# A change to a kernel

A Trainium2 kernel in raw Bass. Each change is traced through the code before it is run; then its result is given, and at the end why.

## The kernel

This version passes the check below. Parts that the changes do not touch are left out, as marked.

~~~python
from contextlib import ExitStack
import concourse.bass as bass
from concourse import mybir
ALU = mybir.AluOpType
ACT = mybir.ActivationFunctionType
F32 = mybir.dt.float32
BF16 = mybir.dt.bfloat16
U8 = mybir.dt.uint8
I8 = mybir.dt.int8
U32 = mybir.dt.uint32
F8 = mybir.dt.float8e4
F8W = mybir.dt.float8e5
I32 = mybir.dt.int32
AXX = mybir.AxisListType.X
# ... lines 15 to 17 left out
NP = T * P
# ... lines 19 to 21 left out
E = 8
# ... lines 23 to 25 left out
RUN_TILES = 2 * T + E - 1
SLOT_TILES = RUN_TILES
# ... lines 28 to 30 left out
V_AT = MASK_AT + MASK_WORDS
# ... lines 32 to 50 left out
def program(nc, x_in, adjT, w0T, w0, r0, w1, w1T, uv1, proj_wT, bias1, proj_b1,
            gate0, gate_b0, m0w1, m0b1, m0w2, m0b2, gate1, gate_b1, ln_g1, ln_b1, m1w1, m1b1, m1w2, m1b2,
            qd, xd, xe, xs, out):
    ctx = ExitStack()
    with ctx:
        def sb(name, shape, dt=F32):
            return ctx.enter_context(nc.sbuf_tensor(name, shape, dt))
        def sem(name):
            held.append(nc.alloc_semaphore(name=name))
            return held[-1]
# ... lines 61 to 66 left out
        bank = [ctx.enter_context(nc.psum_tensor(f"bank{i}", [P, 512], F32)) for i in range(8)]
        X = sb("X", [P, T * D])
# ... lines 69 to 97 left out
        tile_no = sb("tile_no", [P, SLOT_TILES])
# ... lines 99 to 101 left out
        slot_row = sb("slot_row", [P, SLOT_TILES], I32)
        expert_of = sb("expert_of", [1, SLOT_TILES], I32)
        slot_w = sb("slot_w", [P, SLOT_TILES])
# ... lines 105 to 119 left out
        def constants_gpsimd(pool):
# ... lines 121 to 136 left out
            pool.iota(tile_no[:, :], [[1, SLOT_TILES]], base=0, channel_multiplier=0,
# ... lines 138 to 161 left out
        class Attention:
# ... lines 163 to 274 left out
            def back_load(self, eng, which):
                tiles = [T * c // self.BACK for c in range(self.BACK + 1)]
                to, of = ((X, xd), (words(V_AT, T * D), xe))[which]
# ... lines 278 to 281 left out
            def back_vector(self, v):
                tiles = [T * c // self.BACK for c in range(self.BACK + 1)]
                other = words(V_AT, T * D)
                for c in range(self.BACK):
                    a, b = tiles[c], tiles[c + 1]
                    v.wait_ge(self.x_back[c], 32)
                    v.tensor_tensor(X[:, a * D:b * D], X[:, a * D:b * D], other[:, a * D:b * D], ALU.add
# ... lines 289 to 307 left out
            def values_vector(self, v):
# ... lines 309 to 316 left out
                if H > 1:
                    v.memset(V.rearrange("p (c n) -> p c n", n=65)[:, :, 64:65], 1.0)
                    v.tensor_tensor(self.pbias[:, 0:D], self.pbias[:, 0:D], self.pbias[:, D:2 * D],
                                    ALU.add).then_inc(self.pb, 1)
# ... lines 321 to 324 left out
                def norm(i, s):
                    t = 2 * i + s
                    v.wait_ge(self.tp_ready[s], i + 1)
                    v.tensor_scalar(self.xn[s], X[:, at(t * D, D)], mv[:, at(t, 1)], rstd[:, at(t, 1)],
                                    ALU.subtract, ALU.mult).then_inc(self.xn_ready[s], 1)
                def keep(i, s):
# ... lines 331 to 333 left out
                    if H > 1:
                        v.tensor_copy(V[:, at(t * VW, VW)].rearrange("p (h n) -> p h n", n=65)[:, :, 0:64],
                                      vb[:, 0:D].rearrange("p (h n) -> p h n", n=64))
                        v.tensor_tensor(X[:, at(t * D, D)], X[:, at(t * D, D)], self.pbias[:, 0:D],
                                        ALU.add).then_inc(self.pb, 1)
                        v.wait_ge(self.pb, t + 2)
                        v.tensor_tensor(X[:, at(t * D, D)], bank[5 + s][:, 0:D], X[:, at(t * D, D)], ALU.add)
# ... lines 341 to 398 left out
            def reach_vector(self, v):
# ... lines 400 to 403 left out
                v.tensor_reduce(reach[:, 0:H], sj, AXX, ALU.max).then_inc(self.reach_part, 1)
                v.tensor_reduce(reach[:, H:2 * H], sj, AXX, ALU.min, negate=True).then_inc(self.reach_part, 1)
# ... lines 406 to 409 left out
                v.tensor_reduce(self.best[0:H2, :], bank[7][0:H2, 0:P], AXX, ALU.max).then_inc(self.reach_best, 1)
# ... lines 411 to 416 left out
            def bins_vector(self, v):
                L, H, B = self.L, self.L.H, self.L.B
                sj = s_all[:, 0:H * T].rearrange("p (h t) -> p h t", t=T)
                v.tensor_tensor(bin_w[:, 0:H], reach_all[:, 0:H], reach_all[:, H:2 * H], ALU.add
# ... lines 421 to 426 left out
                v.scalar_tensor_tensor(out=top_add[:, 0:H], in0=bin_w[:, 0:H], scalar=0.125, in1=s_min[:, 0:H],
                                       op0=ALU.mult, op1=ALU.add).then_inc(self.bin_steps, 1)
                v.wait_ge(const_ready, CONSTS)
                for h in range(H):
                    v.tensor_scalar(edges[:, h * B:(h + 1) * B], bin_no[:, 0:B], bin_w[:, h:h + 1], s_min[:, h:h + 1],
                                    ALU.mult, ALU.add).then_inc(self.edge_ready, 1)
# ... lines 433 to 435 left out
                for h in range(H):
                    v.tensor_tensor(above[:, h, :, :],
                                    sj[:, h, :].rearrange("p (t o) -> p t o", o=1).to_broadcast([P, T, B]),
                                    e3[:, h, :].rearrange("p (o b) -> p o b", o=1).to_broadcast([P, T, B]),
                                    ALU.is_ge).then_inc(self.above_ready, 1)
            def far_vector(self, v):
                H = self.L.H
                st = self.far_steps
                v.tensor_reduce(far[:, :], reach_all[:, 0:2 * H], AXX, ALU.max).then_inc(st, 1)
                v.tensor_tensor(edges[:, 0:H], reach_all[:, 0:H], reach_all[:, H:2 * H], ALU.add).then_inc(st, 1)
                v.wait_ge(st, 2)
                v.tensor_reduce(edges[:, H:H + 1], edges[:, 0:H], AXX, ALU.max).then_inc(st, 1)
# ... lines 448 to 515 left out
            def rows_vector(self, v):
# ... lines 517 to 528 left out
                for h in range(H):
                    v.tensor_reduce(f3[:, h, :], self.cpos.rearrange("p (t h b) -> p h t b", h=H, b=B)[:, h, :, :],
                                    AXX, ALU.add).then_inc(self.found_done, 1)
                v.wait_ge(self.found_done, H)
                for h in range(H):
                    v.tensor_scalar(m_row[:, h * T:(h + 1) * T], found[:, h * T:(h + 1) * T], bin_w[:, h:h + 1],
                                    top_add[:, h:h + 1], ALU.mult, ALU.add).then_inc(self.top_done, 1)
# ... lines 536 to 538 left out
                v.tensor_tensor(m, si, m, ALU.add).then_inc(self.m_steps, 1)
# ... lines 540 to 543 left out
                v.tensor_tensor(q_cols[:, 0:HT], si, found[:, 0:HT], ALU.subtract).then_inc(self.m_steps, 1)
                v.scalar_tensor_tensor(out=q_cols[:, HT:2 * HT], in0=si, scalar=SLOPE, in1=found[:, 0:HT],
                                       op0=ALU.mult, op1=ALU.subtract).then_inc(self.m_steps, 1)
# ... lines 547 to 594 left out
            def attend_vector(self, v):
                L, H, W = self.L, self.L.H, self.L.W
                def body(b, bp, r, nt):
# ... lines 598 to 626 left out
                    v.scalar_tensor_tensor(out=den[:, 0:nt * H], in0=den[:, 0:nt * H], scalar=0.0,
                                           in1=den[:, 0:nt * H], op0=ALU.is_equal, op1=ALU.add
# ... lines 629 to 632 left out
                    for n in range(nt):
                        t = b * self.nt + n
                        for h in range(H):
                            xh = X[:, at(t * D + h * 64, 64)]
                            last = v.scalar_tensor_tensor(out=xh, in0=bank[n][:, h * 65:h * 65 + 64],
                                                          scalar=rden[:, n * H + h:n * H + h + 1], in1=xh,
                                                          op0=ALU.mult, op1=ALU.add)
                    last.then_inc(self.acc_free, 1)
                    v.wait_ge(self.acc_free, b + 1 + 1)
                    v.sem_inc(self.rows_free[r], 1)
# ... lines 643 to 679 left out
            def single_vector(self, v):
# ... lines 681 to 703 left out
                def body(b, bp, r, nt, earlier_block=None):
# ... lines 705 to 719 left out
                    v.sem_inc(self.rows_free[r], 1)
# ... lines 721 to 751 left out
            def gelu_vector(self, v):
                with v.Fori(0, PAIRS) as i:
                    v.wait_ge(self.out_ready, i + 1)
                    xs = X[:, at(i * 2 * D, 2 * D)]
                    v.tensor_tensor(xs, xs, self.attn_out[:, at(i * 2 * D, 2 * D)], ALU.add
                                    ).then_inc(self.x_added, 1)
            def gelu_sync(self, sp):
                with sp.Fori(0, PAIRS) as i:
                    sp.wait_ge(self.x_added, i + 1)
                    sp.dma_start(xd[at(i * 2 * P, 2 * P), :].rearrange("(t p) d -> p t d", p=P),
# ... lines 762 to 764 left out
        class Signed:
# ... lines 766 to 769 left out
            STEPS = T // STEP
# ... lines 771 to 826 left out
            def sign_scalar(self, a):
# ... lines 828 to 834 left out
                for h in range(H):
                    def body(j, r, nt, h=h):
                        b = h * 7 + 2 * j + r
                        def step(st, chunks, slot):
                            c = 4 * st
                            a.wait_ge(self.neg_ready[slot], (b if slot == 2 else b * 3 + st // 2) + 1)
                            a.sem_inc(self.waited["a"], 1)
                            for q in range(chunks):
                                last = a.activation(self.sign[slot].bitcast(F8W)[:, q * W:q * W + nt * P],
                                                    self.row[r][:, 0:nt * P], ACT.Sigmoid, scale=STEEP,
                                                    bias=self.steep_sj[:, h * T + c + q:h * T + c + q + 1],
                                                    saturate=False)
                            last.then_inc(self.sign_ready[slot], 1)
# ... lines 848 to 852 left out
                        a.sem_inc(self.row_used[r], 1)
# ... lines 854 to 860 left out
            def part_scale(self, v, h, group, chunks):
                c0, nth, f, out_ = self.part_views(h, group, chunks)
                vals = V[:, at(c0 * VW, chunks * VW)].rearrange("p (c n) -> p c n", c=chunks)[
                    :, :, h * self.HC:(h + 1) * self.HC]
                v.wait_ge(self.parts_ready, nth + 1)
                for kind, e in enumerate((self.exp_sj, d_all)):
                    last = v.tensor_tensor(f[:, kind, :, :], vals,
                                           e[:, at(h * T + c0, chunks)].rearrange("p (c o) -> p c o", o=1)
                                           .to_broadcast([P, chunks, self.HC]), ALU.mult)
                last.then_inc(self.scale_steps, 1)
            def part_round(self, v, h, group, chunks, g):
                _, nth, f, out_ = self.part_views(h, group, chunks)
                v.wait_ge(self.scale_steps, nth * 4 + 2 * g + 1)
                v.tensor_copy(out_[:, :, :, g, :], f).then_inc(self.scale_steps, 1)
            def part_rest(self, v, h, group, chunks):
                _, nth, f, out_ = self.part_views(h, group, chunks)
                v.wait_ge(self.scale_steps, nth * 4 + 2)
                v.tensor_tensor(f, f, out_[:, :, :, 0, :], ALU.subtract).then_inc(self.scale_steps, 1)
            def part_low(self, v, h, group, chunks):
                _, nth, f, out_ = self.part_views(h, group, chunks)
                v.wait_ge(self.scale_steps, nth * 4 + 4)
                v.sem_inc(self.waited["dve"], 1)
                v.tensor_tensor(out_[:, :, :, 2, :], f, out_[:, :, :, 1, :], ALU.subtract).then_inc(self.parts_ready, 1)
# ... lines 884 to 889 left out
            def split_vector(self, v):
# ... lines 891 to 893 left out
                for h in range(H):
                    v.tensor_scalar(top[:, h * T:(h + 1) * T], si[:, h * T:(h + 1) * T], reach_all[:, h:h + 1], None,
                                    ALU.add).then_inc(st, 1)
# ... lines 897 to 900 left out
                v.tensor_tensor(q_cols[:, 0:HT], si, low, ALU.subtract).then_inc(st, 1)
                v.scalar_tensor_tensor(out=q_cols[:, HT:2 * HT], in0=si, scalar=SLOPE, in1=low, op0=ALU.mult,
                                       op1=ALU.subtract).then_inc(st, 1)
# ... lines 904 to 907 left out
                def step(b, k, c, chunks, nt, sslot, sn, slot, n_slot, nth):
                    w = nt * P // 4
                    def ring(t):
                        return t.bitcast(U32).rearrange("p (q w) -> p q w", w=W // 4)[:, 0:chunks, 0:w]
                    m = m32[:, at(c * NW, chunks * NW)].rearrange("p (q w) -> p q w", w=NW)[:, :, at(k * (W // 4), w)]
                    sg = ring(self.sign[sslot])
                    pos, neg = (ring(t) for t in self.split[slot])
                    v.wait_ge(self.sign_ready[sslot], sn + 1)
                    v.wait_ge(self.split_used[slot], n_slot + 1)
                    v.scalar_tensor_tensor(out=pos, in0=sg, scalar=1, in1=m, op0=ALU.logical_shift_left,
                                           op1=ALU.bitwise_and).then_inc(self.pos_ready, 1)
                    v.scalar_tensor_tensor(out=neg, in0=sg, scalar=0x08080808, in1=m, op0=ALU.bitwise_xor,
                                           op1=ALU.bitwise_and).then_inc(self.neg_ready[slot], 1)
# ... lines 921 to 923 left out
                def fold_sum(first, last, h, k, j, r, nt):
                    if first == 0:
                        v.wait_ge(self.split_used[2], h * 7 + k + 2)
                    for n in range(first, min(last, nt)):
                        done = v.tensor_reduce(self.sums[:, n * 2 * HC:(n + 1) * 2 * HC]
                                               .rearrange("p (k x) -> p k x", k=2),
                                               bank[r * NT + n][:, 0:6 * HC]
                                               .rearrange("p (k g x) -> p k x g", k=2, g=3), AXX, ALU.add)
                        if n == nt - 1:
                            done.then_inc(st_, 1)
                            v.wait_ge(st_, (h * 7 + k) * 7 + 1)
                            v.sem_inc(self.bank_free[r], 1)
                def fold_scale(h, k, j, r, nt):
                    ac = q_cols[:, 0:2 * H * T].rearrange("p (k q) -> p q k", k=2)[:, at(h * T + k * NT, nt), :]
                    v.tensor_tensor(sums4(nt), sums4(nt), ac.rearrange("p n (k o) -> p n k o", o=1)
                                    .to_broadcast([P, nt, 2, HC]), ALU.mult).then_inc(st_, 1)
                def fold_kinds(h, k, j, r, nt):
                    s4 = sums4(nt)
                    v.wait_ge(st_, (h * 7 + k) * 7 + 2)
                    v.tensor_tensor(s4[:, :, 0, :], s4[:, :, 0, :], s4[:, :, 1, :], ALU.add).then_inc(st_, 1)
                def fold_den(h, k, j, r, nt):
                    dn = sums4(nt)[:, :, 0, HC - 1]
                    v.wait_ge(st_, (h * 7 + k) * 7 + 3)
                    v.scalar_tensor_tensor(out=den[:, 0:nt], in0=dn, scalar=0.0, in1=dn, op0=ALU.is_equal,
                                           op1=ALU.add).then_inc(st_, 1)
# ... lines 949 to 951 left out
                def fold_norm(h, k, j, r, nt):
                    o = sums4(nt)[:, :, 0, 0:64]
                    v.wait_ge(st_, (h * 7 + k) * 7 + 5)
                    v.tensor_tensor(o, o, rden[:, 0:nt].rearrange("p (n o) -> p n o", o=1)
                                    .to_broadcast([P, nt, 64]), ALU.mult).then_inc(st_, 1)
                def fold_out(h, k, j, r, nt):
# ... lines 958 to 960 left out
                    v.tensor_tensor(xh, xh, sums4(nt)[:, :, 0, 0:64], ALU.add).then_inc(st_, 1)
                    v.wait_ge(st_, base + 7)
                    v.sem_inc(self.waited["dve"], 1)
# ... lines 964 to 1020 left out
            def products_tensor(self, pe):
                H, W, NT, KW = self.H, self.W, self.NT, self.KW
                with pe.Fori(0, H // 2) as hp:
                    for p in range(2):
                        h = 2 * hp + p
                        def body(j, r, nt):
# ... lines 1027 to 1029 left out
                            for st in range(self.STEPS + 1):
                                slot, nth = (st % 2, b * 3 + st // 2) if st < self.STEPS else (2, b)
                                pe.wait_ge(self.parts_ready, h * 7 + st + 2)
                                pe.wait_ge(self.pos_ready, b * 7 + st + 2)
                                pe.wait_ge(self.neg_ready[slot], nth + 2)
                                pe.sem_inc(self.waited["pe"], 1)
# ... lines 1036 to 1046 left out
        class Experts:
            def __init__(self, hidden, tag, weights_at, scratch_at, second_norm):
                self.HID, self.tag, self.second_norm = hidden, tag, second_norm
# ... lines 1050 to 1083 left out
                self.gate_b = words(k, E)
# ... lines 1085 to 1087 left out
                self.end = words(k, E)
# ... lines 1089 to 1091 left out
                self.tile_e = words(k, SLOT_TILES)
                k += SLOT_TILES
                self.xn = [words(k + s * D, D) for s in range(2)]
                self.fills = words(k, E * T)
                self.below = words(k, SLOT_TILES * E)
                k += 2 * D
                self.xt = [words(k + s * D, D) for s in range(2)]
                self.spare = words(k, SLOT_TILES)
# ... lines 1100 to 1116 left out
                if second_norm:
# ... lines 1118 to 1122 left out
                half, places, tiles_ = PAIRS * D, PAIRS * P, PAIRS * 2 * SLOT_TILES
# ... lines 1124 to 1147 left out
                self.sd_ready = sem(tag + "sd_ready")
                self.rstd_ready = sem(tag + "rstd_ready")
                self.x_spilled = sem(tag + "x_spilled")
                self.lg_done = sem(tag + "lg_done")
                self.route = sem(tag + "route")
                self.exps = sem(tag + "exps")
# ... lines 1154 to 1159 stand in the diff
                self.xn_stored = [sem(f"{tag}xn_stored{s}") for s in range(2)]
                self.ysum_ready = sem(tag + "ysum_ready")
                self.w1_loaded = [sem(f"{tag}w1_loaded{s}") for s in range(2)]
                self.b_loaded = sem(tag + "b_loaded")
                self.w2_loaded = sem(tag + "w2_loaded")
                self.x_scaled = sem(tag + "x_scaled")
                self.scales_ready = sem(tag + "scales_ready")
                self.lng_loaded = sem(tag + "lng_loaded")
# ... lines 1168 to 1181 left out
            def route_sync(self, sp, gate_w, gate_b, b1m, w2m, total, ln):
                sp.dma_start(self.gate.rearrange("p (k e) -> p k e", e=E),
                             gate_w.rearrange("(k p) e -> p k e", p=P)).then_inc(self.loaded, 16)
                sp.dma_start(self.gate_b, gate_b.partition_broadcast(P)).then_inc(self.loaded, 16)
                if self.second_norm:
                    sp.dma_start(self.ln_g, ln[0]).then_inc(self.lng_loaded, 16)
                    sp.dma_start(self.ln_b, ln[1]).then_inc(self.lng_loaded, 16)
                    sp.dma_start(total[0:NP, :].rearrange("(t p) d -> p t d", p=P),
                                 X[:, :].rearrange("p (t d) -> p t d", d=D)).then_inc(self.x_spilled, 16)
                def load_w2(parts):
                    n = w2m.shape[1] // 8
                    for g in parts:
                        sp.dma_start(self.W2[:, g * n:(g + 1) * n], w2m[:, g * n:(g + 1) * n]
                                     ).then_inc(self.w2_loaded, 16)
                load_w2(range(4))
                for g in range(2):
                    sp.wait_ge(self.x_scaled, (g + 1) * PAIRS)
                    sp.dma_start(xs[g * PAIRS * P:(g + 1) * PAIRS * P, :].rearrange("(t p) d -> p t d", p=P),
                                 X[:, g * PAIRS * D:(g + 1) * PAIRS * D].rearrange("p (t d) -> p t d", d=D)
                                 ).then_inc(self.xn_stored[g], 16)
                load_w2(range(4, 8))
                for g in range(2):
                    sp.wait_ge(self.xn_stored[g], 16)
                if self.second_norm:
                    sp.dma_start(self.b1, b1m).then_inc(self.b_loaded, 16)
                    sp.wait_ge(self.x_spilled, 16)
                    sp.wait_ge(self.lng_loaded, 32)
            def route_vector(self, v):
# ... lines 1210 to 1212 left out
                def step(ins):
                    n[0] += 1
                    ins.then_inc(r, 1)
                    v.wait_ge(r, n[0])
                scale = rstd[:, :]
                if self.second_norm:
# ... lines 1219 to 1221 left out
                    v.tensor_scalar(self.scale_x, self.scale_x, EPS, None, ALU.add).then_inc(self.var_ready, 1)
# ... lines 1223 to 1230 left out
                with v.Fori(0, PAIRS) as i:
                    for s in range(2):
                        t = 2 * i + s
                        v.wait_ge(self.tp_ready[s], i + 1)
                        v.tensor_scalar(self.xn[s], X[:, at(t * D, D)], mv[:, at(t, 1)], rstd[:, at(t, 1)],
                                        ALU.subtract, ALU.mult).then_inc(self.xn_ready[s], 1)
# ... lines 1237 to 1239 left out
                def spread(a):
                    return a.rearrange("p (t o) -> p t o", o=1).to_broadcast([P, T, E])
                def spread_t(a):
                    return a.rearrange("p (o e) -> p o e", o=1).to_broadcast([P, T, E])
                v.wait_ge(self.lg_done, T)
                v.wait_ge(self.loaded, 32)
                step(v.tensor_tensor(lg3, bank[2][:, 0:TE].rearrange("p (t e) -> p t e", e=E), spread_t(self.gate_b),
                                     ALU.add))
                for top, pick in ((self.top1, self.pick1), (self.top2, self.pick2)):
                    p3 = pick.rearrange("p (t e) -> p t e", e=E)
                    step(v.tensor_reduce(top, lg3, AXX, ALU.max))
                    step(v.tensor_tensor(w3, lg3, spread(top), ALU.is_equal))
                    step(v.tensor_tensor(w3, w3, spread_t(order8[:, :]), ALU.mult))
                    step(v.tensor_reduce(self.best, w3, AXX, ALU.max))
                    step(v.tensor_tensor(p3, w3, spread(self.best), ALU.is_equal))
                    if top is self.top1:
                        step(v.tensor_tensor(w3, lg3, spread(top), ALU.subtract))
                        v.tensor_copy(self.posx, self.work).then_inc(self.picked, 1)
                        step(v.scalar_tensor_tensor(out=self.logits, in0=pick, scalar=-3.0e38, in1=self.logits,
                                                    op0=ALU.mult, op1=ALU.add))
                v.tensor_tensor(self.e2, self.top2, self.top1, ALU.subtract).then_inc(self.picked, 1)
                v.tensor_tensor(self.routed, self.pick1, self.pick2, ALU.add).then_inc(self.picked, 1)
                v.wait_ge(self.exps, 2)
                if self.second_norm:
                    step(v.tensor_scalar(self.sums, self.e2, 1.0, None, ALU.add))
                else:
                    step(v.tensor_reduce(self.sums, self.posx.rearrange("p (t e) -> p t e", e=E), AXX, ALU.add))
# ... lines 1267 to 1272 left out
                for e in range(E):
                    last = v.tensor_tensor_scan(i3[:, e, :], ones_t[:, :], w3[:, :, e], 0.0, ALU.mult, ALU.add)
                step(last)
                f3 = self.fills.rearrange("p (e t) -> p e t", t=T)
                step(v.tensor_tensor(f3, i3[:, :, T - 1:T].to_broadcast([P, E, T]),
                                     fill_at[:, :].rearrange("p (o t) -> p o t", o=1).to_broadcast([P, E, T]),
                                     ALU.is_gt))
# ... lines 1280 to 1285 stand in the diff
                step(v.tensor_tensor(p3, p3, spread_t(self.base), ALU.add))
                step(v.tensor_tensor(self.posx, bank[3][:, 0:TE], self.posx, ALU.add))
                for k, pick in enumerate((self.pick1, self.pick2)):
                    step(v.tensor_tensor(self.work, self.posx, pick, ALU.mult))
                    step(v.tensor_reduce(self.best, w3, AXX, ALU.add))
                    step(v.tensor_copy(self.slot_i[:, k * T:(k + 1) * T], self.best))
# ... lines 1292 to 1295 left out
                G = SLOT_TILES
                v.wait_ge(self.places_ready, 1)
                for c in range(4):
                    q, b = slice(c * PAIRS, (c + 1) * PAIRS), c % 2
                    ids = row_id[:, c % 2 * PAIRS:(c % 2 + 1) * PAIRS]
                    def over(a, n):
                        return a.rearrange("p (q o) -> p q o", o=1).to_broadcast([P, PAIRS, n])
                    tiles_ = self.hot_tile[b].rearrange("p (q k g) -> p q k g", q=PAIRS, k=2)
                    v.wait_ge(self.hot_used[b], c // 2 + 1)
                    if c < 2:
                        v.wait_ge(self.xn_stored[b], 16)
                    v.tensor_tensor(self.hot_place[b].rearrange("p (q m) -> p q m", m=P),
                                    self.place_no.rearrange("p (o m) -> p o m", o=1).to_broadcast([P, PAIRS, P]),
                                    over(self.place_of[:, q], P), ALU.is_equal)
                    step(v.tensor_tensor(tiles_[:, :, 1, :],
                                         tile_no[:, :].rearrange("p (o g) -> p o g", o=1)
                                         .to_broadcast([P, PAIRS, G]),
                                         over(self.tile_of[:, q], G), ALU.is_equal))
# ... lines 1314 to 1334 stand in the diff
                    a.wait_ge(self.var_ready, 2)
                    a.activation(self.scale_x, self.scale_x, ACT.Sqrt).then_inc(self.sd_ready, 1)
                def turned(i):
                    for s in range(2):
                        a.wait_ge(self.tp_ready[s], i + 2)
                        a.copy(self.xt[s], bank[s][:, 0:D]).then_inc(self.xt_ready[s], 1)
                def scaled(i):
                    for s in range(2):
                        t = 2 * i + s
                        xv = X[:, at(t * D, D)]
                        a.activation(xv, xv, ACT.Identity, scale=self.scale_x[:, at(t, 1)],
                                     bias=self.shift_x[:, at(t, 1)]).then_inc(self.x_scaled, 1)
                with a.Fori(0, 3) as i:
                    turned(i)
                if self.second_norm:
                    a.wait_ge(self.x_spilled, 16)
                a.wait_ge(self.scales_ready, 1)
                with a.Fori(3, PAIRS) as i:
                    turned(i)
                    scaled(i - 3)
                with a.Fori(PAIRS - 3, PAIRS) as i:
                    scaled(i)
                a.wait_ge(self.picked, 3)
                a.activation(self.posx, self.posx, ACT.Exp).then_inc(self.exps, 1)
                a.activation(self.e2, self.e2, ACT.Exp).then_inc(self.exps, 1)
            def route_tensor(self, pe):
                pe.wait_ge(self.loaded, 32)
                def turn(i, s):
                    pe.wait_ge(self.xn_ready[s], i + 2)
                    pe.wait_ge(self.xt_ready[s], i + 1)
                    for k in range(KC):
                        last = pe.transpose(bank[s][:, k * P:(k + 1) * P], self.xn[s][:, k * P:(k + 1) * P],
                                            ident[:, :])
                    last.then_inc(self.tp_ready[s], 1)
                def logits_of(i, s):
                    pe.wait_ge(self.xt_ready[s], i + 2)
                    for k in range(KC):
                        last = pe.matmul(bank[2][:, at((2 * i + s) * E, E)], self.xt[s][:, k * P:(k + 1) * P],
                                         self.gate[:, k * E:(k + 1) * E], start=(k == 0), stop=(k == KC - 1))
                    last.then_inc(self.lg_done, 1)
                turn(0, 0)
                with pe.Fori(0, PAIRS - 1) as i:
                    for s in range(2):
                        turn(i + s, 1 - s)
                        logits_of(i, s)
                turn(PAIRS - 1, 1)
                for s in range(2):
                    logits_of(PAIRS - 1, s)
                pe.wait_ge(self.picked, 3)
                pe.matmul(bank[3][:, 0:T * E], earlier[:, :], self.routed, start=True, stop=True)
                pe.matmul(bank[4][:, 0:T * E], ones[:, :], self.routed, start=True, stop=True
                          ).then_inc(self.cnt_done, 1)
                pe.matmul(bank[5][:, 0:2 * SLOT_TILES], zeros[:, 0:P], zeros[:, 0:2 * SLOT_TILES],
                          start=True, stop=True)
                for c in range(4):
                    pe.wait_ge(self.hot_ready[c % 2], c // 2 + 1)
                    for q in range(PAIRS):
                        last = pe.matmul(bank[5][:, 0:2 * SLOT_TILES],
                                         self.hot_place[c % 2][:, q * P:(q + 1) * P],
                                         self.hot_tile[c % 2][:, q * 2 * SLOT_TILES:(q + 1) * 2 * SLOT_TILES],
                                         start=False, stop=False, skip_group_check=True)
                    last.then_inc(self.hot_used[c % 2], 1)
# ... lines 1397 to 1409 stand in the diff
                with sp.Fori(0, RUN_TILES // 2 - 1) as i:
                    for s in range(2):
                        sp.wait_ge(self.h_ready[s], i + 2)
                        load_w1(2 * i + s + 2, s)
                sp.wait_ge(self.h_ready[0], RUN_TILES // 2 + 1)
                load_w1(RUN_TILES - 1, 0)
                for s in range(2):
                    sp.wait_ge(self.w1_loaded[s], 16 * (RUN_TILES // 2 + 1 - s))
            def tiles_gpsimd(self, pool, totals):
                n_to = len(totals)
                def gather(g):
# ... lines 1421 to 1428 stand in the diff
                        gather(g + 4)
                    pool.wait_ge(self.ry_ready[g % 2], g // 2 + 2)
                    if n_to == 1 and g > 0:
                        pool.wait_ge(self.added[(g - 1) % 2], 16 * ((g - 1) // 2 + 1))
                    pool.indirect_dma_start(totals[g % n_to][:, :],
                                            bass.IndirectOffsetOnAxis(ap=slot_row[:, g:g + 1], axis=0),
                                            self.ry[g % 2], None, compute_op=ALU.add).then_inc(self.added[g % 2], 16)
                for s in range(2):
                    pool.wait_ge(self.added[s], 16 * (RUN_TILES // 2 + 1 - s))
            def tiles_tensor(self, pe):
# ... lines 1439 to 1442 left out
                            last = pe.matmul(bank[2 * s + c // 4][:, c % 4 * P:(c % 4 + 1) * P],
                                             self.W1[s][:, k * HID + c * P:k * HID + (c + 1) * P],
                                             self.rxt[s][:, k * P:(k + 1) * P], start=(k == 0), stop=(k == KC - 1))
                    last.then_inc(self.h_ready[s], 1)
                def turn_x(q):
                    for k in range(KC):
# ... lines 1449 to 1454 stand in the diff
                pe.wait_ge(self.xgt_ready[0], 2)
                turn_x(1)
                pe.wait_ge(self.w1_loaded[0], 16)
                hidden(0)
                pe.wait_ge(self.w2_loaded, 16 * 8)
                def tile(j, q):
# ... lines 1461 to 1472 left out
                    e = pe.value_load(expert_of[0:1, at(g, 1)], min_val=0, max_val=E - 1)
# ... lines 1474 to 1485 left out
            def tiles_scalar(self, a):
                HC = self.HC
                def keep_x(g, s):
                    if not self.second_norm:
                        a.copy(self.rxt[s], bank[4][:, 0:D]).then_inc(self.xgt_ready[s], 1)
                        return
                    e = a.value_load(expert_of[0:1, at(g, 1)], min_val=0, max_val=E - 1)
                    for k in range(KC):
                        last = a.activation(self.rxt[s][:, k * P:(k + 1) * P], bank[4][:, k * P:(k + 1) * P],
# ... lines 1495 to 1500 stand in the diff
                a.wait_ge(self.b_loaded, 32)
                def tile(i, s, more):
                    e = a.value_load(expert_of[0:1, at(2 * i + s, 1)], min_val=0, max_val=E - 1)
                    a.wait_ge(self.h_ready[s], i + 2)
                    a.wait_ge(self.y_ready[s], i + 1)
                    for c in range(HC):
# ... lines 1507 to 1511 left out
                        a.wait_ge(self.tx_ready[s], i + 3)
                        keep_x(2 * i + s + 2, s)
                with a.Fori(0, RUN_TILES // 2 - 1) as i:
                    for s in range(2):
                        tile(i, s, True)
                tile(RUN_TILES // 2 - 1, 0, True)
# ... lines 1518 to 1523 stand in the diff
                    e = v.value_load(expert_of[0:1, at(g, 1)], min_val=0, max_val=E - 1)
                    v.wait_ge(self.y_ready[s], i + 2)
                    if not isinstance(i, int) or i > 0:
                        v.wait_ge(self.added[s], 16 * i)
                    v.tensor_tensor(self.ysum[s], bank[5 + s][:, 0:D], self.b2[:, at(e * D, D)], ALU.add
                                    ).then_inc(self.ysum_ready, 1)
                    v.wait_ge(self.ysum_ready, g + 1)
                    v.tensor_scalar(self.ry[s], self.ysum[s], slot_w[:, at(g, 1)], None, ALU.mult
# ... lines 1532 to 1536 left out
                with v.Fori(1, slices + 1) as i:
                    if not self.second_norm:
# ... lines 1539 to 1546 left out
        def layer_norm_stats(v, sems, nth=1, done=False):
# ... lines 1548 to 1552 left out
            v.wait_ge(sems.stat, T * nth)
            st = stats[:, :].rearrange("p (t k) -> p t k", k=6)
            half_sum, half_diff, m2 = mv[:, 0:T], mv[:, T:2 * T], mv[:, 2 * T:3 * T]
            v.tensor_tensor(half_sum, st[:, :, 1], st[:, :, 4], ALU.add).then_inc(sems.aggr, 1)
            v.tensor_tensor(half_diff, st[:, :, 1], st[:, :, 4], ALU.subtract).then_inc(sems.aggr, 1)
            v.tensor_tensor(m2, st[:, :, 2], st[:, :, 5], ALU.add).then_inc(sems.aggr, 1)
            v.wait_ge(sems.aggr, 6 * nth - 3)
# ... lines 1560 to 1562 left out
            v.wait_ge(sems.aggr, 6 * nth - 1)
            v.scalar_tensor_tensor(out=m2, in0=m2, scalar=1.0 / D, in1=half_diff, op0=ALU.mult, op1=ALU.add
                                   ).then_inc(sems.aggr, 1)
            v.wait_ge(sems.aggr, 6 * nth)
            v.tensor_scalar(rstd[:, :], m2, EPS, None, ALU.add).then_inc(sems.var_ready, 1)
            v.wait_ge(sems.sd_ready, nth)
            v.reciprocal(rstd[:, :], rstd[:, :]).then_inc(sems.rstd_ready, 1)
            v.wait_ge(sems.rstd_ready, nth)
        def layer_norm_sqrt(a, sems, nth=1):
            a.wait_ge(sems.var_ready, nth)
# ... lines 1573 to 1576 left out
        def give_ones(eng, sems):
            for free in sems:
                eng.sem_inc(free, 1)
        with nc.Block() as block:
            @block.sync
            def _(sp):
                loads_sync(sp)
                give_ones(sp, a0_ones[0::2])
            @block.scalar
            def _(a):
                A0.values_sync(a)
            @block.tensor
            def _(pe):
                give_ones(pe, a0_ones[1::2])
            @block.gpsimd
            def _(pool):
                constants_gpsimd(pool)
        with nc.Block() as block:
            @block.sync
            def _(sp):
                A0.rows_sync(sp)
            @block.gpsimd
            def _(pool):
                mask_loads_gpsimd(pool, A0.w_loaded)
            @block.vector
            def _(v):
                v.wait_ge(x_loaded, 32)
                A0.values_vector(v)
                A0.reach_vector(v)
                A0.bins_vector(v)
                A0.count_vector(v)
                A0.rows_vector(v)
            @block.scalar
            def _(a):
                A0.values_scalar(a)
                A0.count_scalar(a)
                A0.rows_scalar(a)
            @block.tensor
            def _(pe):
                A0.values_tensor(pe)
                A0.reach_tensor(pe)
                A0.count_tensor(pe)
                A0.rows_tensor(pe)
        X0 = Experts(512, "x0_", V_AT, 38016, False)
        x0_sems, x0_ones = hand_over()
        with nc.Block() as block:
            @block.sync
            def _(sp):
                A0.attend_sync(sp)
                give_ones(sp, x0_ones)
                for t in (xs, xd, out):
                    sp.dma_start(t[NP:NP + P, :], zeros[:, :].bitcast(F32)).then_inc(spare_clean, 16)
                A0.gelu_sync(sp)
                sp.wait_ge(spare_clean, 48)
            @block.gpsimd
            def _(pool):
                pool.dma_start(xe.rearrange("(t p) d -> p t d", p=P),
                               zeros[:, :].bitcast(F32).rearrange("p (o d) -> p o d", o=1).to_broadcast([P, T + 1, D])
                               ).then_inc(xe_clean, 16)
                pool.wait_ge(xe_clean, 16)
            @block.vector
            def _(v):
                A0.single_vector(v)
                A0.gelu_vector(v)
            @block.scalar
            def _(a):
                A0.single_scalar(a)
                A0.gelu_scalar(a)
            @block.tensor
# ... lines 1646 to 1689 stand in the diff
        q1_sems, q1_ones = hand_over()
        with nc.Block() as block:
            @block.sync
            def _(sp):
                A1.back_load(sp, 0)
                give_ones(sp, q1_ones)
                A1.own_row_sync(sp)
            @block.vector
            def _(v):
                A1.back_vector(v)
                A1.values_vector(v)
                A1.reach_vector(v)
                A1.far_vector(v)
            @block.scalar
            def _(a):
                A1.back_load(a, 1)
                A1.values_sync(a)
                A1.values_scalar(a)
                A1.own_row_scalar(a)
            @block.tensor
            def _(pe):
                A1.values_tensor(pe)
                A1.reach_tensor(pe)
                A1.own_row_tensor(pe)
        nc.clear_and_free_semaphores(A1.before_attend)
        nc.all_engine_barrier()
        X1 = Experts(1024, "x1_", 0, 40960, True)
        x1_sems, x1_ones = hand_over()
        with nc.Block() as block:
            @block.sync
            def _(sp):
                with sp.If(sp.value_load(is_far[0:1, 0:1], min_val=0, max_val=1) > 0):
                    A1.rows_sync(sp)
                    A1.attend_sync(sp)
                with sp.Else():
                    Q1.row_sync(sp)
                give_ones(sp, x1_ones)
            @block.vector
            def _(v):
                with v.If(v.value_load(is_far[0:1, 0:1], min_val=0, max_val=1) > 0):
                    A1.bins_vector(v)
                    A1.count_vector(v)
                    A1.rows_vector(v)
                    A1.attend_vector(v)
                with v.Else():
                    Q1.split_vector(v)
            @block.scalar
            def _(a):
                with a.If(a.value_load(is_far[0:1, 0:1], min_val=0, max_val=1) > 0):
                    A1.count_scalar(a)
                    A1.rows_scalar(a)
                    A1.attend_scalar(a)
                with a.Else():
                    Q1.sign_scalar(a)
            @block.tensor
            def _(pe):
                with pe.If(pe.value_load(is_far[0:1, 0:1], min_val=0, max_val=1) > 0):
                    A1.count_tensor(pe)
                    A1.rows_tensor(pe)
                    pe.wait_ge(A1.qt_copied, 2)
                    A1.attend_tensor(pe)
# ... lines 1751 to 1757 stand in the diff
    import numpy as np
    import concourse.bacc as bacc
    from concourse.bass_utils import run_bass_kernel_spmd as run
    x = np.asarray(x)
    xp = np.zeros((NP, D), x.dtype)
    xp[:NODES] = x
# ... lines 1764 to 1787 left out
    arrays.update({
        "gate0": np.asarray(L0_ffn_gate_w), "gate_b0": np.asarray(L0_ffn_gate_b),
        "m0w1": up(L0_ffn_W1), "m0b1": cols(L0_ffn_b1),
        "m0w2": down(L0_ffn_W2), "m0b2": np.asarray(L0_ffn_b2).reshape(-1),
        "gate1": np.asarray(L1_ffn_Wr), "gate_b1": np.asarray(L1_ffn_br),
        "ln_g1": cols(L1_ffn_ln_g), "ln_b1": cols(L1_ffn_ln_b),
        "m1w1": up(L1_ffn_W1), "m1b1": cols(L1_ffn_b1),
        "m1w2": down(L1_ffn_W2), "m1b2": np.asarray(L1_ffn_b2).reshape(-1),
# ... lines 1796 to 1802 left out
    xd = nc.dram_tensor("xd", (NP + P, D), F32, kind="Internal").ap()
    xe = nc.dram_tensor("xe", (NP + P, D), F32, kind="Internal").ap()
    xs = nc.dram_tensor("xs", (NP + P, D), F32, kind="Internal").ap()
    program(nc, out=out, qd=qd, xd=xd, xe=xe, xs=xs, **args)
    r = run(nc, [arrays], core_ids=[0])
    return r.results[0]["out"][:NODES]
~~~

## The check

Each version is built for the chip and then run in the instruction-level simulator with its race detector on. The run must end, and the outputs must be finite and agree with the reference within bounds. A version can fail by a data race, a semaphore race, a deadlock, NaN or inf, wrong values, a read of memory that it has not written, or a refusal by the build. The simulator fills memory that was never written with NaN and refuses most reads of bytes that still belong to an earlier tile.

## Change 1, to the kernel above

~~~diff
--- before.py
+++ after.py
@@ -1154,6 +1154,9 @@
                 self.picked = sem(tag + "picked")
                 self.cnt_done = sem(tag + "cnt_done")
                 self.tiles_known = sem(tag + "tiles_known")
+                self.ends_known = sem(tag + "ends_known")
+                self.table_steps = sem(tag + "table_steps")
+                self.slots_ready = sem(tag + "slots_ready")
                 self.hot_ready = [sem(f"{tag}hot_ready{s}") for s in range(2)]
                 self.hot_used = [sem(f"{tag}hot_used{s}") for s in range(2)]
                 self.places_ready = sem(tag + "places_ready")
@@ -1280,6 +1283,7 @@
                 step(v.tensor_reduce(self.used, f3, AXX, ALU.add))
                 step(v.tensor_tensor_scan(self.end, ones_t[:, 0:E], self.used, 0.0, ALU.mult, ALU.add))
                 step(v.tensor_tensor(self.base, self.end, self.used, ALU.subtract))
+                v.sem_inc(self.ends_known, 1)
                 step(v.tensor_scalar(self.base, self.base, float(P), None, ALU.mult))
                 p3 = self.posx.rearrange("p (t e) -> p t e", e=E)
                 step(v.tensor_tensor(p3, i3.rearrange("p e t -> p t e"), w3, ALU.subtract))
@@ -1314,21 +1318,13 @@
                     step(v.tensor_tensor(tiles_[:, :, 0, :], tiles_[:, :, 1, :], over(ids, G), ALU.mult))
                     v.tensor_tensor(tiles_[:, :, 1, :], tiles_[:, :, 1, :], over(wt[:, q], G), ALU.mult
                                     ).then_inc(self.hot_ready[b], 1)
-                b3 = self.below.rearrange("p (g e) -> p g e", e=E)[0:1]
-                step(v.tensor_tensor(b3, self.end[0:1].rearrange("p (o e) -> p o e", o=1)
-                                     .to_broadcast([1, SLOT_TILES, E]),
-                                     tile_no[0:1].rearrange("p (g o) -> p g o", o=1).to_broadcast([1, SLOT_TILES, E]),
-                                     ALU.is_le))
-                step(v.tensor_reduce(self.tile_e[0:1], b3, AXX, ALU.add))
-                step(v.tensor_scalar(self.tile_e[0:1], self.tile_e[0:1], float(E - 1), None, ALU.min))
-                v.tensor_copy(expert_of[:, :], self.tile_e[0:1]).then_inc(self.tiles_known, 1)
                 for k in range(2):
                     v.wait_ge(self.hot_used[k], 3)
                 step(v.tensor_scalar(self.spare, bank[5][:, 0:G], 0.0, spare_row[:, :],
                                      ALU.is_equal, ALU.mult))
                 v.scalar_tensor_tensor(out=slot_row[:, :], in0=bank[5][:, 0:G], scalar=1.0,
-                                       in1=self.spare, op0=ALU.subtract, op1=ALU.add)
-                v.tensor_copy(slot_w[:, :], bank[5][:, G:2 * G])
+                                       in1=self.spare, op0=ALU.subtract, op1=ALU.add).then_inc(self.slots_ready, 1)
+                v.tensor_copy(slot_w[:, :], bank[5][:, G:2 * G]).then_inc(self.slots_ready, 1)
             def route_scalar(self, a):
                 layer_norm_sqrt(a, self)
                 if self.second_norm:
@@ -1397,13 +1393,35 @@
             def route_gpsimd(self, pool):
                 pool.iota(self.place_no, [[1, P]], base=0, channel_multiplier=0,
                           allow_small_or_imprecise_dtypes=True).then_inc(self.places_ready, 1)
+                pool.wait_ge(self.ends_known, 1)
+                b3 = self.below.rearrange("p (g e) -> p g e", e=E)[0:1]
+                pool.tensor_tensor(b3, tile_no[0:1].rearrange("p (g o) -> p g o", o=1)
+                                   .to_broadcast([1, SLOT_TILES, E]),
+                                   self.end[0:1].rearrange("p (o e) -> p o e", o=1)
+                                   .to_broadcast([1, SLOT_TILES, E]),
+                                   ALU.subtract).then_inc(self.table_steps, 1)
+                pool.wait_ge(self.table_steps, 1)
+                pool.tensor_scalar(b3, b3, -1.0, 1.0, ALU.max, ALU.add).then_inc(self.table_steps, 1)
+                pool.wait_ge(self.table_steps, 2)
+                pool.tensor_scalar(b3, b3, 1.0, None, ALU.min).then_inc(self.table_steps, 1)
+                for nth, n in ((3, 4), (4, 2), (5, 1)):
+                    pool.wait_ge(self.table_steps, nth)
+                    pool.tensor_tensor(b3[:, :, 0:n], b3[:, :, 0:n], b3[:, :, n:2 * n], ALU.add
+                                       ).then_inc(self.table_steps, 1)
+                pool.wait_ge(self.table_steps, 6)
+                pool.tensor_scalar(self.tile_e[0:1], b3[:, :, 0], float(E - 1), None, ALU.min
+                                   ).then_inc(self.table_steps, 1)
+                pool.wait_ge(self.table_steps, 7)
+                pool.tensor_copy(expert_of[:, :], self.tile_e[0:1]).then_inc(self.tiles_known, 1)
             def tiles_sync(self, sp, w1m, b1m, b2m):
                 size = KC * self.HID
                 def load_w1(g, s):
                     e = sp.value_load(expert_of[0:1, at(g, 1)], min_val=0, max_val=E - 1)
                     sp.dma_start(self.W1[s], w1m[:, at(e * size, size)]).then_inc(self.w1_loaded[s], 16)
+                sp.wait_ge(self.tiles_known, 1)
                 for s in range(2):
                     load_w1(s, s)
+                sp.wait_ge(self.slots_ready, 2)
                 if not self.second_norm:
                     sp.dma_start(self.b1, b1m).then_inc(self.b_loaded, 16)
                 sp.dma_start(self.b2, b2m.partition_broadcast(P)).then_inc(self.b_loaded, 16)
@@ -1421,8 +1439,13 @@
                     pool.indirect_dma_start(self.rx[g % 4], None, xs[:, :],
                                             bass.IndirectOffsetOnAxis(ap=slot_row[:, g:g + 1], axis=0)
                                             ).then_inc(self.rx_loaded[g % 4], 16)
+                pool.wait_ge(self.slots_ready, 2)
+                for s in range(2):
+                    pool.wait_ge(self.xn_stored[s], 16)
                 for g in range(4):
                     gather(g)
+                if self.second_norm:
+                    pool.wait_ge(self.x_spilled, 16)
                 for g in range(RUN_TILES):
                     if g + 4 < RUN_TILES:
                         pool.wait_ge(self.tx_ready[g % 2], g // 2 + 2)
@@ -1449,6 +1472,7 @@
                         last = pe.transpose(bank[4][:, k * P:(k + 1) * P], self.rx[q][:, k * P:(k + 1) * P],
                                             ident[:, :])
                     last.then_inc(self.tx_ready[q % 2], 1)
+                pe.wait_ge(self.tiles_known, 1)
                 pe.wait_ge(self.rx_loaded[0], 16)
                 turn_x(0)
                 pe.wait_ge(self.rx_loaded[1], 16)
@@ -1495,6 +1519,9 @@
                                             ACT.Identity, scale=self.ln_g[:, at(e * KC + k, 1)],
                                             bias=self.ln_b[:, at(e * KC + k, 1)])
                     last.then_inc(self.xgt_ready[s], 1)
+                a.wait_ge(self.tiles_known, 1)
+                if self.second_norm:
+                    a.wait_ge(self.lng_loaded, 32)
                 for s in range(2):
                     a.wait_ge(self.tx_ready[s], 2)
                     keep_x(s, s)
@@ -1518,6 +1545,8 @@
                 tile(RUN_TILES // 2 - 1, 1, False)
                 tile(RUN_TILES // 2, 0, False)
             def tiles_vector(self, v):
+                v.wait_ge(self.tiles_known, 1)
+                v.wait_ge(self.slots_ready, 2)
                 v.wait_ge(self.b_loaded, 32)
                 def tile(i, s):
                     g = 2 * i + s
@@ -1646,44 +1675,34 @@
             def _(pe):
                 A0.single_tensor(pe)
         nc.clear_and_free_semaphores(a0_sems)
-        def experts_blocks(X_, totals, next_ones, gate_w, gate_b, w1m, b1m, w2m, b2m, ln=None):
+        def experts_block(X_, totals, next_ones, gate_w, gate_b, w1m, b1m, w2m, b2m, ln=None):
             with nc.Block() as block:
                 @block.sync
                 def _(sp):
                     X_.route_sync(sp, gate_w, gate_b, b1m, w2m, totals[0], ln)
-                @block.gpsimd
-                def _(pool):
-                    X_.route_gpsimd(pool)
-                @block.vector
-                def _(v):
-                    X_.route_vector(v)
-                @block.scalar
-                def _(a):
-                    X_.route_scalar(a)
-                @block.tensor
-                def _(pe):
-                    X_.route_tensor(pe)
-            with nc.Block() as block:
-                @block.sync
-                def _(sp):
+                    sp.wait_ge(X_.tiles_known, 1)
                     give_ones(sp, next_ones)
                     X_.tiles_sync(sp, w1m, b1m, b2m)
                 @block.gpsimd
                 def _(pool):
+                    X_.route_gpsimd(pool)
                     X_.tiles_gpsimd(pool, totals)
                 @block.vector
                 def _(v):
+                    X_.route_vector(v)
                     X_.tiles_vector(v)
                 @block.scalar
                 def _(a):
+                    X_.route_scalar(a)
                     X_.tiles_scalar(a)
                 @block.tensor
                 def _(pe):
+                    X_.route_tensor(pe)
                     X_.tiles_tensor(pe)
         A1 = Attention(L1, "a1_")
         a1_sems, a1_ones = hand_over()
         a1_sems = [s for s in a1_sems if s not in A1.before_attend]
-        experts_blocks(X0, [xd, xe], a1_ones, gate0, gate_b0, m0w1, m0b1, m0w2, m0b2)
+        experts_block(X0, [xd, xe], a1_ones, gate0, gate_b0, m0w1, m0b1, m0w2, m0b2)
         nc.clear_and_free_semaphores(x0_sems)
         nc.all_engine_barrier()
         Q1 = Signed(A1, "q1_")
@@ -1751,7 +1770,7 @@
                 with pe.Else():
                     Q1.products_tensor(pe)
         nc.clear_and_free_semaphores(a1_sems + q1_sems)
-        experts_blocks(X1, [out], [], gate1, gate_b1, m1w1, m1b1, m1w2, m1b2, (ln_g1, ln_b1))
+        experts_block(X1, [out], [], gate1, gate_b1, m1w1, m1b1, m1w2, m1b2, (ln_g1, ln_b1))
 def kernel(x, adj, L0_gnn_W, L0_gnn_r, L0_ffn_gate_w, L0_ffn_gate_b, L0_ffn_W1, L0_ffn_b1, L0_ffn_W2, L0_ffn_b2,
            L1_gnn_weight, L1_gnn_weight_u, L1_gnn_weight_v, L1_gnn_bias, L1_gnn_proj_w, L1_gnn_proj_b,
            L1_ffn_Wr, L1_ffn_br, L1_ffn_ln_g, L1_ffn_ln_b, L1_ffn_W1, L1_ffn_b1, L1_ffn_W2, L1_ffn_b2):
~~~

### Trace

1. Hunks in order.
- The `Experts` semaphores gain `ends_known`, `table_steps` and `slots_ready`.
- `route_vector` gains `v.sem_inc(self.ends_known, 1)` after `base = end - used`.
- The `b3`/`tile_e`/`expert_of` group leaves `route_vector`. The `slot_row` and `slot_w` writes now each increment `slots_ready`.
- `route_gpsimd` builds `below`, `tile_e` and `expert_of`, using `table_steps`.
- `tiles_sync` waits `tiles_known` 1 before W1, then `slots_ready` 2 before the biases.
- `tiles_gpsimd` waits `slots_ready` 2, both `xn_stored` at 16, and for the second norm `x_spilled` 16.
- `tiles_tensor` and `tiles_scalar` wait `tiles_known`. The scalar one also waits `lng_loaded` 32 in the second norm.
- `tiles_vector` waits `tiles_known` and `slots_ready` 2.
- Two blocks become one. `give_ones(sp, next_ones)` now follows a wait on `tiles_known`, and the barrier between route and tiles is gone.

2. Does Pool read a finished `end`? `step` increments `r` and waits `r >= n[0]`. The scan into `self.end` and the subtract into `self.base` have therefore both completed when the sequencer executes `sem_inc(ends_known)`. The next instruction rewrites `self.base`, not `self.end`. Pool waits `ends_known` 1. The bare increment would be early without that wait, but the wait stands directly before it.

3. Does `below` trample something live? It shares its start with `xn` and `fills`. The printed allocation runs from `self.xn` through `k += 2 * D` with only those three names there.
- `fills` is last read by the reduce into `used`, which was stepped before `ends_known`.
- `xn` is last read by PE transposes. Those precede `xt_ready`, then the logits matmuls, then `lg_done`, and Vector waited `lg_done` at T.
- `below` needs `SLOT_TILES * E` words, the same span as before.
- `i3`, read after `ends_known`, is defined on left-out lines. The printed lines put nothing else in this region.
- `spare` begins at `xt`, after `k += 2 * D`, so Vector's write to it is not at the start of `below`. The numeric size of D is left out, and the old code already kept `below` there while `spare` was written right after it. With the two now concurrent, an overrun of `below` past `2 * D` would matter.

4. That overrun deserves a number. `bank[n][:, h * 65:h * 65 + 64]` must fit 512 columns, so H is at most 7, and `with pe.Fori(0, H // 2)` suggests an even H. For H = 6, D = 384 and 2D = 768 words. The split stage uses `b * 3 + st // 2` with `STEPS + 1` equal to 7 steps of at most four chunks, which gives T near 26 and SLOT_TILES near 59. Then `below` is 59 * 8 = 472 words, under 768. The exact constants are unseen.

5. Arithmetic of the table. The old value was 1 where `end <= tile`. The new one takes `tile - end`, an integer: max with -1, plus 1, min with 1.
- end 3, tile 2: -1, then 0, then 0.
- end 3, tile 3: 0, then 1, then 1.
- end 3, tile 58: 55, then 56, then 1.
- end 59, tile 0: -59, then -1, then 0.

All agree with the old test. The in-place folds take columns 0:4 += 4:8, 0:2 += 2:4 and 0:1 += 1:2. Output equals in0 exactly and in1 is disjoint, so all eight are summed. The cap at E-1 is kept.

6. `table_steps` by hand. Subtract gives 1. The second operation waits 1 and gives 2; the third waits 2 and gives 3. The folds wait 3, 4, 5 and give 4, 5, 6. The cap waits 6 and gives 7, and the copy waits 7 and increments `tiles_known`. Every Pool read after a Pool write has a completion wait. All operands are one partition of SBUF, fp32 except the I32 output of the copy. No PSUM is involved, which the Trainium skill's GPSIMD page forbids to Pool. Only subtract, max, add and min are used. The Trainium skill does not list Pool's allowed ALU operations one by one; it describes Pool elementwise arithmetic as ordinary.

7. `expert_of` readers. Sync, PE, Scalar and Vector each use `value_load` and each now has `wait_ge(self.tiles_known, 1)` first. Pool does no `value_load` in the printed lines. One increment meets all of these waits.

8. `slot_row` and `slot_w`. Both Vector instructions increment, and 2 requires both. Pool's gathers use `slot_row` after the wait, and `tiles_vector` reads `slot_w` after its own wait. `spare` was completed by `step` before it was read.

9. DRAM orders lost with the barrier. Gathers read `xs`, written by the `xn_stored` DMAs; Pool waits 16 on both. The scatter adds read and write `out` in the second norm, where the spill writes rows 0:NP; Pool waits `x_spilled` before its first scatter. For X0, `xd` and `xe` were finished in the previous block.

10. Could SBUF written by tiles overlay routing data? `hot_place` and `hot_tile` evidently sit in X, given `v.wait_ge(self.xn_stored[b], 16)`. Their PE reads end at `hot_used` 3, and Vector waits that before `slots_ready`. The gathers into `rx` and the `b2` load wait `slots_ready`. `rxt`, hidden and `ry` writes follow `rx_loaded` by way of PE. The exception is W1, loaded after `tiles_known` only, while hot matmuls may still run. Its address lines are left out; the constructor has a `weights_at` separate from `scratch_at`, which points away from X and the scratch. `b1` of the second norm keeps its old place and order.

11. PSUM. Suspicion: `turn_x` writes bank 4 and `hidden` writes banks 0 to 3 while routing still reads.
- Banks 0 and 1 are read by Scalar's `turned`; PE waited `xt_ready` before the logits.
- Banks 2, 3, 4 and 5 are read by Vector, all issued before `slots_ready`. The bank 2 and 3 reads and the bank 5 read into `spare` completed under `step`, and the bank 5 reads into `slot_row` and `slot_w` carry the increments. The bank 4 read is on left-out lines before `used`, feeding stepped results.
- PE waits `rx_loaded[0]` 16, and that gather follows Pool's `slots_ready` wait.

The chain Vector, Pool, DMA, PE orders all of these.

12. Loads. Scalar needs `ln_g` and `ln_b`: `lng_loaded` 32 is waited. `b_loaded` 32 is b1 plus b2, 16 each, in both layers. W2 is waited at 128 on PE.

13. Next layer's ones. `a1_ones` may be numbers freed by `clear_and_free_semaphores(a0_sems)`, with no explicit barrier after it. Sync now waits `tiles_known`, which comes from Pool after Vector, and Vector had already waited on PE and Scalar. So whichever engine clears, the clear precedes the increments. For X1 the list is empty.

14. Cycle check. Pool's `places_ready` iota is issued before it waits `ends_known`, so Vector's hot loop is not starved. Vector's `hot_used` needs PE, and PE reaches `tiles_known` only after its hot matmuls. Sync stores `xs` before waiting `tiles_known`. Pool waits `slots_ready` after having given `tiles_known`. Vector's `slots_ready` needs neither Sync's W1 nor `tiles_known`. There is no cycle. Six more semaphores in all, three per instance, are a small growth.

15. Weighing. Every printed value crossing the removed barrier has a wait. The riskiest new access is the early W1 load beside the hot matmuls, guarded only by `sp.wait_ge(self.tiles_known, 1)` and by W1's placement apart from them. Next is Pool writing `below`, closed by `pool.wait_ge(self.ends_known, 1)`. An unseen overlap would show as a data race. The forecast is a pass.

Verdict before the run: it passes the check (chance of passing: 84 in 100).

### Result

The version passed the check. It also gave the right result on a Trainium2 chip.

## Why change 1 passed

A near version failed with a semaphore race:

~~~text
SemaphoreRace: SP (I-2314) increments semaphore 133:a1_tp_ready0 from 0 to 1 but is not ordered after Pool (I-2294), which cleared it: on hardware the increment may land before that and be discarded.
~~~

From that version to this one:

~~~diff
--- before.py
+++ after.py
@@ -1681,4 +1681,5 @@
                 def _(sp):
                     X_.route_sync(sp, gate_w, gate_b, b1m, w2m, totals[0], ln)
+                    sp.wait_ge(X_.tiles_known, 1)
                     give_ones(sp, next_ones)
                     X_.tiles_sync(sp, w1m, b1m, b2m)
~~~

The removed barrier between the two blocks also separated a clear from the next layer's first increments. Pool clears semaphores after the preceding block. The message names `133:a1_tp_ready0`, and the clear is likely `nc.clear_and_free_semaphores(a0_sems)`, whose numbers the `A1` semaphores then reuse. SP increments them in `give_ones(sp, next_ones)`, now in the same block as routing.

In the near version nothing in `route_sync` leads back to Pool: the printed waits are on DMA completions and on Scalar's `x_scaled`. SP's increment (I-2314) was therefore not ordered after Pool's clear (I-2294), and the `tiles_known` wait inside `tiles_sync` came after `give_ones`.

The added `sp.wait_ge(X_.tiles_known, 1)` closes this. Its only increment is on Pool's `tensor_copy` into `expert_of`, which comes after the clear on Pool's own stream and after Pool's waits on `ends_known` and `table_steps`. SP cannot pass until Pool is past the clear.

The deciding rule comes from the message: an increment not ordered after the clear may be discarded. In the kernel before the change, the end of the routing block stood between them. The other uses that crossed that boundary have their own waits, such as `slots_ready`, `xn_stored` and `x_spilled`.

The trace in hindsight. Step 13 decided it: it named the reused numbers and followed `tiles_known` from Pool back to the clear.

The recount agrees: `table_steps` reaches 7, `w2_loaded` is waited at 128, `hot_used` ends at 3, and two instances add six semaphores.

Step 4 rested on a guess, "For H = 6", and on an unprinted T. Step 10 guessed where W1 lies, step 3 left `i3` open, and step 11 placed the bank 4 read on left-out lines. The simulator pass, with its race detector on, settles that none of these is a race there. The chip run settles only that its result was right.

To carry over. When two blocks are merged, check that the first increments of semaphores cleared before the merged block wait on something the clearing engine does after the clear, as well as checking the data that crossed the old boundary.
